# A change to a kernel

A Trainium2 kernel in raw Bass. Each change is traced through the code before it is run; then its result is given, and at the end why.

## The inputs

The reference program's inputs, by name, type and shape:

~~~text
x: float32 [1250, 512]
src: int32 [40000]
dst: int32 [40000]
L0_gnn_w_self: float32 [512, 512]
L0_gnn_w_neigh: float32 [512, 512]
L0_gnn_bias: float32 [512]
L0_gnn_gamma: float32 [512]
L0_gnn_beta: float32 [512]
L0_mix_w_qkv: float32 [512, 1536]
L0_mix_proj_mat: float32 [8, 64, 64]
L0_mix_w_proj: float32 [512, 512]
L0_mix_b_proj: float32 [512]
L0_ffn_ln_scale: float32 [512]
L0_ffn_ln_bias: float32 [512]
L0_ffn_shared_in_w: float32 [2048, 512]
L0_ffn_shared_out_w: float32 [512, 1024]
L0_ffn_shared_out_b: float32 [512]
L0_ffn_expert_in_w: float32 [2048, 512]
L0_ffn_expert_out_weight: float32 [8, 512, 1024]
L0_ffn_expert_out_bias: float32 [8, 512]
L0_ffn_group_gate_w: float32 [2, 512]
L0_ffn_expert_gate_w: float32 [8, 512]
L0_ffn_group_bias: float32 [2]
L0_ffn_expert_bias: float32 [8]
~~~

## The kernel

This version passes the check below. Parts that the changes do not touch are left out, as marked.

~~~python
from contextlib import ExitStack
import numpy as np
import concourse.bass as bass
from concourse import mybir
F32 = mybir.dt.float32
F16 = mybir.dt.float16
I32 = mybir.dt.int32
ALU = mybir.AluOpType
ACT = mybir.ActivationFunctionType
AX = mybir.AxisListType
NODES = 1250
EDGES = 40000
DIM = 512
HEADS = 8
HD = DIM // HEADS
HID = 1024
EXP = 8
EPG = 4
P = 125
TILES = NODES // P
C = DIM // 128
J = HID // 128
PAIRS = HEADS // 2
ETILES = EDGES // P
BLK = 125
NBLK = NODES // BLK
SUB = 25
SUBS = BLK // SUB
NSUB = NODES // SUB
CH = 8
KEYS = SUB * TILES
ROUNDS = ETILES // CH
EXTRA = NBLK * ROUNDS
WIN = 12
WK = WIN * TILES
STEP, BACK = 4, 6
WS_OF = [min(max(STEP * k - BACK, 0), SUB - WIN) for k in range(CH)]
ITEMS = EXTRA + 1
FIX = NBLK - 1
KPH = 5
KTMP = 3
# ... lines 42 to 48 stand in the diff
RING = 4
KRING = 4
ROUND = 1.5 * 2.0 ** 23
EPS = 1e-5
WS = 256.0
HS = 16.0
NSLOT = 8
NSTG = 2
GROUPS = [(0, 4), (4, 4), (8, 2)]
MEANS = [(0, 1, 2), (3, 4, 5), (6, 7), (8, 9)] + [()] * 8
PARTS = [(0, 112), (112, P)]
U_V, U_PROJ, U_SELF, U_NEIGH = 0, 1, 2, 3
U_EIN, U_SIN, U_EXP = 4, 8, 12
U_SOUT = U_EXP + 2 * EXP
UNITS = U_SOUT + 2
TOPK = 2
ST = 128
NT = (TOPK * NODES - EXP) // ST + EXP + 1
NG = NT + 1
PACK = NT
ROWW = 2 * HID
def unit_needs(u):
    if u < NSLOT - 2:
        return None
    old = u - NSLOT
    for last, what in ((-1, ("q_mm", 3 * PAIRS)), (U_V, ("kv_mm", TILES)), (U_PROJ, ("pr_mm", TILES)), (U_NEIGH, ("gn_mm", TILES)), (U_EIN + 3, ("eh_mm", 2 * TILES)),
                       (U_SIN + 3, ("h_mm", 3 * J))):
        if old <= last:
            return what
    return "expert", (old - U_EXP) // 2
def build(nc, a, out):
    with ExitStack() as ctx:
        def sb(name, shape, dt=F32):
            return ctx.enter_context(nc.sbuf_tensor(name, shape, dt))
        def sem(name):
            return ctx.enter_context(nc.semaphore(name))
        PS = ctx.enter_context(nc.psum_tensor("banks", [128, 8, 512], F32))
        ps = [PS[:, i, :] for i in range(8)]
        x = sb("x", [P, TILES, DIM])
        xnf = sb("xn", [128, TILES, DIM])
        xn = xnf[0:P]
        xT = sb("xT", [128, 2, C, NODES], F16)
        nacc, nagg = 2 * NBLK * DIM, 2 * C * NODES
        big = sb("big", [128, nacc + nagg], F16)
        W = sb("W", [128, NSLOT, 2, 2048], F16)
        stg = sb("stg", [128, NSTG, 2048])
        aggacc = big[:, 0:nacc].bitcast(F32).rearrange("p (b d) -> p b d", b=NBLK)
        qphi = big[:, 0:2 * PAIRS * NODES].bitcast(F32).rearrange("p (r n) -> p r n", r=PAIRS)
        scr = big[:, nacc:nacc + nagg].bitcast(F32)
        aggT = big[:, nacc:nacc + nagg].rearrange("p (s c n) -> p s c n", s=2, c=C)
        hT = big[:, 0:2 * J * NODES].rearrange("p (s j n) -> p s j n", s=2, j=J)
# ... lines 100 to 102 left out
        ktmp = big[0:P, 1024:7 * 1024].bitcast(F32)
        stv = mscr[0:P, 2048:2048 + 2 * HEADS * (HD + 1)].rearrange("p (b n) -> p b n", b=2)
        hg = [mscr[:, 2048 + 1024 * z:3072 + 1024 * z].bitcast(F16) for z in range(2)]
        ysc = big[:, 0:2048].bitcast(F32)
        hrow = [big[0:P, 2048 * (z + 1):2048 * (z + 2)] for z in range(2)]
        xflat = xT[:, :, :, :].rearrange("p s c n -> p (s c n)")
        hgT = xflat[:, 0:2 * ROWW].rearrange("p (z s j n) -> p z s j n", z=2, s=2, j=J)
        yb = xflat[:, 2 * ROWW:2 * ROWW + 2 * DIM].bitcast(F32)
        yg = [xflat[0:P, 2 * ROWW + 2 * DIM * (k + 1):2 * ROWW + 2 * DIM * (k + 2)].bitcast(F32) for k in range(4)]
# ... lines 112 to 119 left out
        tri = sb("tri", [128, 128])
        one = sb("one", [128, 1])
        ones = sb("ones", [128, 128])
        projbd = big[:, 7 * 1024:8 * 1024].bitcast(F32).rearrange("p (r n) -> p r n", r=PAIRS)
        kvbd = sb("kvbd", [128, PAIRS, HD + 1])
        gcat = sb("gcat", [P, 4 * DIM])
        gam, bet = gcat[:, 0:DIM], gcat[:, DIM:2 * DIM]
        rows16 = sb("rows16", [2, DIM], F16)
        bproj = sb("bproj", [P, DIM])
        kph = [bproj[:, :]] + [mscr[0:P, DIM * z:DIM * (z + 1)] for z in range(KPH - 1)]
        ones16 = sb("ones16", [128, 128], F16)
        ob = sb("ob", [18, DIM])
# ... lines 132 to 140 left out
        gbuf = gcat[:, 2 * DIM:4 * DIM]
        rows = gbuf[0:2, 0:DIM]
# ... lines 143 to 146 left out
        seen = gbuf[:, n0 + n1 + n2:n0 + n1 + n2 + n3].rearrange("p (t n) -> p t n", t=TILES + 1)
        slotf = gbuf[:, 2 * DIM - 3 * TOPK * TILES:].rearrange("p (j k t) -> p j k t", j=3, k=TOPK)
        ident16 = sb("ident16", [128, 128], F16)
        nt8 = sb("nt8", [P, 2, EXP])
        sloti = sb("sloti", [P, 2, TOPK, TILES], I32)
        wch = sb("wch", [P, TOPK, TILES])
        tokid = sb("tokid", [P, TILES], I32)
        zero_i = sb("zero_i", [128, NG], I32)
        tokidx = sb("tokidx", [128, NG], I32)
        etab = sb("etab", [1, 2], I32)
        etabf = sb("etabf", [1, 6])
        cnt9 = sb("cnt9", [P, TILES, 18])
        etabs = sb("etabs", [P, 2 * EW + 2 * NBLK])
        KS = etabs[:, 0:2 * EW].rearrange("p (k n) -> p k n", k=2)
        keyT, srcP = KS[:, 0], KS[:, 1]
        cntT = etabs[0:18, :].bitcast(F16)[:, 0:NODES]
        ob16 = etabs[0:18, NODES // 2:NODES // 2 + DIM // 2].bitcast(F16)
        half16 = big[:, nacc:nacc + nagg]
        ring = [W[0:P, 4 + g, :, :].rearrange("p s n -> p (s n)") for g in range(2)]
        ring += [gcat[:, :].bitcast(F16), half16[0:P, 5400:5400 + CH * (KEYS + 128)]]
        mk0 = big[0:NBLK, 8 * 1024:8 * 1024 + 2 * EXTRA].bitcast(F32)
        mk1 = big[0:NBLK, 9 * 1024:9 * 1024 + 2 * EXTRA].bitcast(F32)
        oht = [b[:, 0:CH * KEYS].rearrange("p (a j b) -> p a j b", a=CH // 2, b=2) for b in ring]
        ohp = [b[:, CH * KEYS:CH * (KEYS + 128)].rearrange("p (a j b) -> p a j b", a=CH // 2, b=2) for b in ring]
        CT = [half16[:, z * NODES:(z + 1) * NODES].rearrange("p (t d) -> p t d", t=TILES) for z in range(2)]
        iotaK = half16[0:P, 9000:9000 + 2 * KEYS].rearrange("p (j b) -> p j b", b=2)
        iotaP = half16[0:P, 9500:9500 + 256].rearrange("p (j b) -> p j b", b=2)
        ohw = [b[:, 0:2 * CH * 128].rearrange("p (k j b) -> p k j b", k=CH, b=2) for b in ring]
        kr = [half16[0:P, 9760 + 2 * CH * z:9760 + 2 * CH * (z + 1)].rearrange("p (k n) -> p k n", k=2) for z in range(KRING)]
        krel = [half16[0:P, 9760 + 2 * CH * z:9760 + 2 * CH * z + CH] for z in range(KRING)]
        srel = [half16[0:P, 9760 + 2 * CH * z + CH:9760 + 2 * CH * (z + 1)] for z in range(KRING)]
        xs = W[0:P, 1:4, :, :].rearrange("p u s n -> p (u s n)")[:, 0:2 * TILES * DIM].rearrange("p (s t n) -> p s t n", s=2, t=TILES)
        first = sb("first", [1, NSUB], I32)
        tab = sb("tab", [1, 2 * ITEMS + 1], I32)
        cntacc = etabs[:, 2 * EW:2 * EW + NBLK]
# ... lines 182 to 188 stand in the diff
        names = ("ld_edges", "ld_x0", "ld_x1", "ld_x2", "ld_wk", "ld_wq", "ld_small", "ld_bd", "ld_bp", "bp_add",
                 "pool_const", "pool_bd", "pool_ch", "dve_ch", "act_ch",
                 "iota_rdy", "rng_T", "rng_S", "first_rdy", "vi_dg", "vi_bc", "vi_red", "vi_row", "ex_row", "ex_col", "ex_pre", "ex_sum", "tab_rdy",
                 "id_rdy", "sq_req", "sq_done", "xn_rdy", "xT_mm", "xT_h", "xT_rdy",
                 "wp_mm", "wp_h", "wp_rdy", "w_h", "w_rdy",
                 "key_rdy", "oh_rdy", "oh_used", "ct_rdy", "deg_mm", "xs_h", "xs_l", "agg_mm", "agg_ev",
                 "x_key", "x_oh", "x_used", "x_ct", "x_mm", "x_add",
                 "an_rdy", "aT_mm", "aT_h", "aT_rdy",
                 "k_mm", "kv_mm", "ring_free", "k_neg", "q_neg", "k_exp", "k_rel", "v_ev", "k_rdy", "kvacc_mm", "kvbd_rdy",
                 "q_mm", "q_exp", "q_rel", "q_rdy",
                 "at_mm", "at_z", "at_rdy", "tT_mm", "tT_h", "tT_rdy", "pr_mm", "pr_add",
                 "gn_mm", "gn_cp",
                 "y_rdy", "yT_mm", "yT_a", "yT_h", "yT_rdy", "gws_rdy", "b_rdy", "v_ones", "gate_mm", "gt_req", "gt_exp", "cnt_rdy", "cntT_mm", "cntT_ev",
                 "eh_mm", "eh_silu", "eh_f", "eh_h", "eh_l", "rt_sel", "rt_mm", "tok_zero", "etab_rdy", "slots_rdy", "tok_put", "tok_ld",
                 "g_rdy", "turned", "hg_h", "hg_l", "me_mm", "y_cp", "y_st",
                 "h_mm", "h_silu", "h_f", "h_h", "h_rdy", "so_mm", "so_add", "yg_use", "stored")
        S = {n: sem(n) for n in names}
        hr_st = [sem(f"hr_st{i}") for i in range(2)]
        g_in = [sem(f"g_in{i}") for i in range(2)]
        yg_in = [sem(f"yg_in{i}") for i in range(4)]
        stg_in = [sem(f"stg_in{i}") for i in range(NSTG)]
        block = ctx.enter_context(nc.Block())
        kvb = [ps[3], ps[5]]
        qb = [ps[0], ps[1], ps[2], ps[4]]
        turned = [PS[:, 4 + 2 * z:6 + 2 * z, :].rearrange("p b (j n) -> p (b j) n", n=ST) for z in range(2)]
        sobank = [ps[i] for i in (1, 2, 3, 4, 5, 6, 7, 0)]
        def kbank(t):
            return ps[2] if t < 6 and t % 2 == 0 else ps[6]
        def borders(eng):
            ends = []
            for z in range(2):
                four = eng.value_load(etab[0:1, z:z + 1], min_val=0, max_val=PACK ** 4 - 1)
                for k in range(4):
                    e = 4 * z + k
                    ends.append(eng.snap((four // PACK ** k) % PACK + 1, min_val=e + 1, max_val=NT - EXP + e + 1))
# ... lines 224 to 227 left out
        def _(sp):
# ... lines 229 to 242 left out
            for u in range(UNITS):
# ... lines 244 to 248 left out
                if u == 0:
# ... lines 250 to 253 left out
                    sp.dma_start(gbias[:, :], a["gbias"].to_broadcast([P, 10])).then_inc(S["ld_small"], 16)
                if u == 3:
                    sp.wait_ge(S["ring_free"], 1)
                    sp.dma_start(rows, a["gnn_bias"].to_broadcast([2, DIM])).then_inc(S["ld_small"], 16)
                    sp.dma_start(gam, a["gamma"].to_broadcast([P, DIM])).then_inc(S["ld_small"], 16)
                    sp.dma_start(bet, a["beta"].to_broadcast([P, DIM])).then_inc(S["ld_small"], 16)
# ... lines 260 to 266 left out
        def _(pool):
            n_ch = [0]
            def link(ins):
                n_ch[0] += 1
                ins.then_inc(S["pool_ch"], 1)
                pool.wait_ge(S["pool_ch"], n_ch[0])
# ... lines 273 to 279 left out
            g.iota(scr[0:P, 1024:1024 + NSUB + 1].bitcast(I32), pattern=[[SUB, NSUB + 1]], base=0, channel_multiplier=0).then_inc(S["iota_rdy"], 1)
            g.iota(scr[0:80, 1080:1084].bitcast(I32), pattern=[[1, 4]], base=0, channel_multiplier=4).then_inc(S["iota_rdy"], 1)
            g.iota(scr[0:16, 1088:1089].bitcast(I32), pattern=[[1, 1]], base=0, channel_multiplier=1).then_inc(S["iota_rdy"], 1)
            g.iota(items_io.bitcast(I32), pattern=[[1, EXTRA]], base=0, channel_multiplier=0).then_inc(S["iota_rdy"], 1)
            link(g.memset(tri[:, :], 0.0))
            link(g.memset(ones[:, :], 1.0))
            link(g.memset(one[:, :], 1.0))
            g.affine_select(out=tri[:, :], in_=tri[:, :], compare_op=ALU.is_ge, fill=1.0, base=0,
                            pattern=[[-1, 128]], channel_multiplier=1).then_inc(S["pool_const"], 1)
            g.memset(ones16[:, :], 1.0).then_inc(S["pool_const"], 1)
            for k0, k1, step in ((0, 2, 0), (2, 5, STEP * TILES), (5, CH, 0)):
                g.iota(wbase[:, :, 0, k0:k1].bitcast(I32), pattern=[[KEYS, NSUB], [step, k1 - k0]], base=WS_OF[k0] * TILES,
# ... lines 292 to 297 left out
            def rows_low(t):
                pool.wait_ge(S["xs_h"], t + 1)
                g.tensor_tensor(xs[:, 1, t, :], xn[:, t, :], xs[:, 0, t, :], ALU.subtract).then_inc(S["xs_l"], 1)
# ... lines 301 to 307 left out
            for t in range(TILES):
                for u in range(2):
                    n = 2 * t + u
                    pool.wait_ge(S["eh_h"], n + 1)
                    g.tensor_tensor(hrow[t % 2][:, HID + 512 * u:HID + 512 * (u + 1)], mscr[0:P, 1024 + 512 * u:1536 + 512 * u],
                                    hrow[t % 2][:, 512 * u:512 * (u + 1)], ALU.subtract).then_inc(S["eh_l"], 1)
# ... lines 314 to 325 left out
            for t0, nt in GROUPS:
                c0, w = t0 * P, nt * P
                for j in range(J):
                    pool.wait_ge(S["h_h"], n + 1)
                    g.tensor_tensor(hT[:, 1, j, c0:c0 + w], mscr[:, 1024 + 512 * (n % 2):1024 + 512 * (n % 2) + w],
                                    hT[:, 0, j, c0:c0 + w], ALU.subtract).then_inc(S["h_rdy"], 1)
# ... lines 332 to 361 left out
        def _(act):
# ... lines 363 to 391 left out
            def key_relu(t):
# ... lines 393 to 397 left out
                s.activation(ktmp[:, o + 512:o + 1024], kbank(t)[0:P, :], ACT.Relu, scale=1 / WS).then_inc(S["k_rel"], 1)
# ... lines 399 to 456 left out
            def counts_out(i, q):
                n = min(2, SUBS - 2 * q)
# ... lines 459 to 465 left out
            for g in range(NFIX):
                i, j = g // SUBS, g % SUBS
# ... lines 468 to 478 left out
                if g in FOLD_AT:
                    wp_high(FOLD_AT[g], ps[6])
            aggregate_out(FIX - 1)
            act.wait_ge(S["tab_rdy"], 1)
            items = act.value_load(tab[0:1, 2 * ITEMS:2 * ITEMS + 1], min_val=1, max_val=ITEMS)
            with act.Fori(0, items) as i:
                for q in range(3):
                    n = min(2, SUBS - 2 * q)
                    act.wait_ge(S["x_used"], i * SUBS + min(2 * q + 2, SUBS))
# ... lines 488 to 490 left out
            act.dma_start(bproj[:, :], a["b_proj"].to_broadcast([P, DIM])).then_inc(S["ld_bp"], 16)
# ... lines 492 to 496 left out
            for t0, nt in GROUPS:
                for r in range(PAIRS):
# ... lines 499 to 506 left out
                    for b in (range(3), range(3, NBLK))[n] if n < 2 else ():
# ... lines 508 to 639 left out
        def _(dve):
# ... lines 641 to 643 left out
            def link(ins):
                n_ch[0] += 1
                ins.then_inc(S["dve_ch"], 1)
                dve.wait_ge(S["dve_ch"], n_ch[0])
            def unit(u):
                dve.wait_ge(S["w_h"], u + 1)
                v.scalar_tensor_tensor(out=W[:, u % NSLOT, 1, :], in0=stg[:, u % NSTG, :], scalar=WS,
                                       in1=W[:, u % NSLOT, 0, :], op0=ALU.mult, op1=ALU.subtract).then_inc(S["w_rdy"], 1)
# ... lines 652 to 673 left out
            def scale_rows(t0, nt):
                rsqrt(5, mv[:, t0:t0 + nt, 1], EPS, t0, nt)
                for t in range(t0, t0 + nt):
                    v.tensor_scalar(xn[:, t, :], x[:, t, :], mv[:, t, 0:1], rs[:, 5, t:t + 1], ALU.subtract,
                                    ALU.mult).then_inc(S["xn_rdy"], 1)
            def xT_low(t):
                dve.wait_ge(S["xT_h"], t + 1)
                v.tensor_tensor(xT[:, 1, :, t * P:(t + 1) * P], ps[t % 2][:, 0:C * P].rearrange("p (c n) -> p c n", c=C),
                                xT[:, 0, :, t * P:(t + 1) * P], ALU.subtract).then_inc(S["xT_rdy"], 1)
            def wp_low(n, bank):
# ... lines 684 to 686 left out
                v.scalar_tensor_tensor(out=Wqp[:, 1, k // 4, :, sl], in0=bank.rearrange("p (c n) -> p c n", c=C), scalar=WS,
                                       in1=Wqp[:, 0, k // 4, :, sl], op0=ALU.mult, op1=ALU.subtract).then_inc(S["wp_rdy"], 1)
            def key_sum(t):
                o = 1024 * (t % KTMP)
                dve.wait_ge(S["k_exp"], t + 1)
                if t >= KPH:
                    dve.wait_ge(S["kvacc_mm"], t - KPH + 1)
                elif t:
                    dve.wait_ge(S["xs_l"], t)
                v.scalar_tensor_tensor(out=kph[t % KPH], in0=ktmp[:, o:o + 512], scalar=1.0, in1=ktmp[:, o + 512:o + 1024],
                                       op0=ALU.mult, op1=ALU.add).then_inc(S["k_rdy"], 1)
# ... lines 698 to 720 left out
            key_sum(0)
            key_sum(1)
            xT_low(6)
            xT_low(7)
            key_sum(2)
            key_sum(3)
# ... lines 727 to 729 left out
            key_sum(4)
# ... lines 731 to 737 left out
            v.tensor_reduce(tmin, dn3, AX.X, ALU.min)
            link(v.tensor_reduce(tmax, dn3, AX.X, ALU.max))
            dve.wait_ge(S["iota_rdy"], 10)
            base = scr[0:80, 1120:1120 + NSUB + 1]
            tnum, tnum1, bnum = scr[0:80, 1180:1184], scr[0:80, 1184:1188], scr[0:NBLK, 2645:2646]
            link(v.tensor_copy(base, scr[0:80, 1024:1024 + NSUB + 1].bitcast(I32)))
# ... lines 744 to 746 left out
            v.tensor_copy(bnum, scr[0:NBLK, 1088:1089].bitcast(I32))
            at = base[:, 0:NSUB].unsqueeze(2).to_broadcast([80, NSUB, 4])
            past = base[:, 1:NSUB + 1].unsqueeze(2).to_broadcast([80, NSUB, 4])
            meets, under = (scr[0:80, o:o + 4 * NSUB].rearrange("p (b q) -> p b q", b=NSUB) for o in (2050, 2256))
            big_t = 1024.0
            link(v.tensor_tensor(meets, tmax.unsqueeze(1).to_broadcast([80, NSUB, 4]), at, ALU.is_ge))
            link(v.tensor_tensor(under, tmin.unsqueeze(1).to_broadcast([80, NSUB, 4]), past, ALU.is_lt))
            link(v.tensor_tensor(meets, meets, under, ALU.mult))
            link(v.tensor_scalar(tnum1, tnum, -1.0, big_t, ALU.mult, ALU.add))
            link(v.tensor_tensor(under, meets, tnum1.unsqueeze(1).to_broadcast([80, NSUB, 4]), ALU.mult))
            link(v.tensor_reduce(scr[0:80, 2460:2460 + NSUB], under, AX.X, ALU.max))
            link(v.tensor_scalar(tnum1, tnum, 1.0, None, ALU.add))
            link(v.tensor_tensor(under, meets, tnum1.unsqueeze(1).to_broadcast([80, NSUB, 4]), ALU.mult))
            v.memset(keep[:, 0:1], 0.0)
            v.tensor_reduce(scr[0:80, 2520:2520 + NSUB], under, AX.X, ALU.max).then_inc(S["rng_T"], 1)
            key_sum(5)
# ... lines 763 to 768 left out
            dve.wait_ge(S["rng_T"], 2)
            lohi = scr[0:NSUB, 2600:2604]
            link(v.tensor_reduce(lohi[:, 0:1], ps[4][0:NSUB, 0:80], AX.X, ALU.max))
            link(v.tensor_reduce(lohi[:, 1:2], ps[0][0:NSUB, 0:80], AX.X, ALU.max))
            link(v.tensor_scalar(lohi[:, 0:1], lohi[:, 0:1], -1.0, big_t, ALU.mult, ALU.add))
            link(v.tensor_scalar(lohi[:, 0:1], lohi[:, 0:1], float(ETILES), None, ALU.min))
            link(v.tensor_tensor(lohi[:, 2:3], lohi[:, 1:2], lohi[:, 0:1], ALU.subtract))
            link(v.tensor_scalar(lohi[:, 2:3], lohi[:, 2:3], 1.0, CH - 1 - (CH - 1) / 2, ALU.max, ALU.add))
            link(v.tensor_scalar(lohi[:, 2:3], lohi[:, 2:3], 1.0 / CH, ROUND, ALU.mult, ALU.add))
            v.tensor_scalar(lohi[:, 2:3], lohi[:, 2:3], -ROUND, None, ALU.add).then_inc(S["rng_S"], 1)
            key_sum(6)
            dve.wait_ge(S["rng_S"], 2)
            rounds, again = scr[0:1, 2610:2610 + NBLK], scr[0:1, 2620:2620 + NBLK]
            v.tensor_copy(first[0:1, :], ps[4][0:1, 0:NSUB]).then_inc(S["first_rdy"], 1)
            v.tensor_reduce(rounds, ps[4][0:1, 64:64 + NSUB].rearrange("p (b j) -> p b j", j=SUBS), AX.X, ALU.max).then_inc(S["ex_row"], 1)
            def start_of(g):
                return dve.value_load(first[0:1, g:g + 1], min_val=0, max_val=ETILES)
            def keys(g, k0):
                v.tensor_tensor(kr[g % KRING], KS[:, :, bass.ds(k0, CH)], wbase[:, g], ALU.subtract).then_inc(S["key_rdy"], 1)
            def windows(g):
                every = [P, CH, 128, 2]
                return v.tensor_tensor(ohw[g % RING], iotaP.unsqueeze(1).to_broadcast(every),
                                       kr[g % KRING].rearrange("p k (a b) -> p (k a) b", b=2).unsqueeze(2).to_broadcast(every), ALU.is_equal)
            def onehots(z, k):
                wide = [P, CH // 2, KEYS, 2]
                v.tensor_tensor(oht[z % RING], iotaK.unsqueeze(1).to_broadcast(wide),
                                krel[k].rearrange("p (a b) -> p a b", b=2).unsqueeze(2).to_broadcast(wide), ALU.is_equal)
                wide = [P, CH // 2, 128, 2]
                return v.tensor_tensor(ohp[z % RING], iotaP.unsqueeze(1).to_broadcast(wide),
                                       srel[k].rearrange("p (a b) -> p a b", b=2).unsqueeze(2).to_broadcast(wide), ALU.is_equal)
            def outside():
                w, lo, hi = (scr[0:80, o:o + 4 * NSUB].rearrange("p (b q) -> p b q", b=NSUB) for o in (2700, 2900, 3100))
                tnum4 = scr[0:80, 1188:1192]
                dve.wait_ge(S["vi_bc"], 1)
                link(v.tensor_scalar(tnum4, tnum, float(STEP), -float(BACK), ALU.mult, ALU.add))
# ... lines 804 to 810 stand in the diff
                link(v.scalar_tensor_tensor(out=hi, in0=hi, scalar=float(WIN - 1), in1=lo, op0=ALU.is_gt, op1=ALU.max))
                link(v.tensor_tensor(hi, hi, meets, ALU.mult))
# ... lines 813 to 819 stand in the diff
            def extras_masks():
                sx, se = scr[0:NBLK, 2630:2631], scr[0:NBLK, 2631:2632]
# ... lines 822 to 828 stand in the diff
                link(v.tensor_scalar(m0, io, sx, None, ALU.is_ge))
                link(v.tensor_scalar(m1, io, se, None, ALU.is_lt))
                link(v.tensor_tensor(m0, m0, m1, ALU.mult))
                link(v.tensor_scalar(m1, io, sv, 1.0, ALU.subtract, ALU.add))
                link(v.tensor_tensor(m1, m1, m0, ALU.mult))
                v.tensor_scalar(m0, m0, bnum, None, ALU.mult).then_inc(S["ex_sum"], 1)
            def extras_table():
# ... lines 836 to 843 stand in the diff
            dve.wait_ge(S["first_rdy"], 1)
            keys(0, start_of(0))
            k0 = start_of(1)
            v.tensor_scalar(scr[0:NSUB, 2700:2700 + NSUB], ident[0:NSUB, 0:NSUB], lohi[:, 0:1], float(STEP), ALU.mult, ALU.mult).then_inc(S["vi_dg"], 1)
            for g in range(NFIX):
                if g >= RING:
                    dve.wait_ge(S["oh_used"], g - RING + 1)
                if g + 1 < NFIX:
                    if g + 1 >= KRING:
                        dve.wait_ge(S["oh_rdy"], g + 2 - KRING)
                    keys(g + 1, k0)
                if g + 2 < NFIX:
# ... lines 856 to 874 stand in the diff
                if g - 4 in FOLD_AT:
                    wp_low(FOLD_AT[g - 4], ps[6])
            v.memset(aggacc[0:BLK, FIX, :], 0.0).then_inc(S["x_add"], 1)
            v.memset(vkeep[:, :], 1.0)
            v.memset(cntacc[:, :], 0.0).then_inc(S["x_add"], 1)
            items = dve.value_load(tab[0:1, 2 * ITEMS:2 * ITEMS + 1], min_val=1, max_val=ITEMS)
            with dve.Fori(0, items) as i:
                r = dve.value_load(tab[0:1, bass.ds(i, 1)], min_val=0, max_val=ROUNDS - 1)
                b = dve.value_load(tab[0:1, bass.ds(i + ITEMS, 1)], min_val=0, max_val=NBLK - 1)
                for j in range(SUBS):
                    lo = dve.value_load(first[0:1, bass.ds(b * SUBS + j, 1)], min_val=0, max_val=ETILES)
                    k0 = dve.snap(lo + r * CH, min_val=0, max_val=EW - CH)
                    rel = dve.snap(b * SUBS + j, min_val=0, max_val=NSUB - 1)
                    if j >= RING:
                        dve.wait_ge(S["x_used"], i * SUBS + (j - RING + 1))
                    else:
                        dve.wait_ge(S["oh_used"], NFIX - RING + 1 + j)
                    if j >= 2:
                        dve.wait_ge(S["x_oh"], i * SUBS + (j - 1))
                    else:
                        dve.wait_ge(S["oh_rdy"], NFIX)
                    v.tensor_tensor(srel[j % 2], srcP[:, bass.ds(k0, CH)], wbase[:, 0, 1, 0:1].to_broadcast([P, CH]), ALU.add)
                    v.tensor_tensor(krel[j % 2], keyT[:, bass.ds(k0, CH)], wbase[:, bass.ds(rel, 1), 0, 0].to_broadcast([P, CH]),
                                    ALU.subtract).then_inc(S["x_key"], 1)
                    dve.wait_ge(S["x_key"], i * SUBS + (j + 1))
                    onehots(NFIX + j, j % 2).then_inc(S["x_oh"], 1)
                dve.wait_ge(S["x_mm"], i + 1)
                dve.wait_ge(S["agg_ev"], FIX)
                v.tensor_tensor(vkeep[:, bass.ds(b, 1)], vkeep[:, bass.ds(b, 1)], keep[0:P, bass.ds(r, 1)], ALU.mult)
                v.scalar_tensor_tensor(out=aggacc[0:BLK, bass.ds(b, 1), :], in0=aggacc[0:BLK, bass.ds(b, 1), :], scalar=keep[0:BLK, bass.ds(r, 1)],
                                       in1=ps[5][0:BLK, :].unsqueeze(1), op0=ALU.mult, op1=ALU.add).then_inc(S["x_add"], 1)
                v.tensor_tensor(cntacc[:, bass.ds(b, 1)], cntacc[:, bass.ds(b, 1)], kvb[0][0:BLK, 420:421], ALU.add).then_inc(S["x_add"], 1)
                dve.wait_ge(S["x_add"], i * 2 + 2 + 2)
            dve.wait_ge(S["deg_mm"], FIX)
            link(v.tensor_tensor(vkeep[:, 0:FIX], kvb[0][0:BLK, 400:400 + FIX], vkeep[:, 0:FIX], ALU.mult))
            link(v.tensor_tensor(cntacc[:, 0:FIX], vkeep[:, 0:FIX], cntacc[:, 0:FIX], ALU.add))
            v.memset(tab[0:1, 0:1], 0).then_inc(S["ring_free"], 1)
            link(v.tensor_scalar(cntacc[:, :], cntacc[:, :], 1.0, None, ALU.max))
            link(v.reciprocal(cntacc[:, :], cntacc[:, :]))
            for b in range(NBLK):
                v.tensor_scalar(aggacc[0:BLK, b, :], aggacc[0:BLK, b, :], cntacc[:, b:b + 1], None, ALU.mult).then_inc(S["an_rdy"], 1)
            def means_T(b):
                dve.wait_ge(S["aT_h"], b + 1)
                v.tensor_tensor(aggT[:, 1, :, b * BLK:(b + 1) * BLK], ps[6 + b % 2][:, 0:C * BLK].rearrange("p (c n) -> p c n", c=C),
                                aggT[:, 0, :, b * BLK:(b + 1) * BLK], ALU.subtract).then_inc(S["aT_rdy"], 1)
            for b in range(NBLK):
# ... lines 921 to 934 left out
            def att(t):
                for h in range(2):
# ... lines 937 to 939 left out
                    v.reciprocal(rs[:, 6 + t % 2, 4 * h:4 * h + 4].unsqueeze(2), pa[:, :, HD:HD + 1]).then_inc(S["at_z"], 1)
                for h in range(2):
# ... lines 942 to 946 left out
                    v.tensor_tensor(attn(t).rearrange("p z (r h n) -> p (z r) h n", r=2, h=2)[:, :, h], pa[:, :, 0:HD],
                                    zz.unsqueeze(2).to_broadcast([P, PAIRS, HD]), ALU.mult).then_inc(S["at_rdy"], 1)
            def attT_low(t):
                dve.wait_ge(S["tT_h"], t + 1)
                v.tensor_tensor(attT(t)[:, 1], ps[6 + t % 2][:, 0:C * P].rearrange("p (c n) -> p c n", c=C), attT(t)[:, 0],
                                ALU.subtract).then_inc(S["tT_rdy"], 1)
# ... lines 953 to 957 left out
            def bias_rows():
                dve.wait_ge(S["ld_small"], 16 * 8)
                link(v.tensor_scalar(rows16[:, :], rows, WS, None, ALU.mult))
                link(v.scalar_tensor_tensor(out=rows, in0=rows, scalar=WS, in1=rows16[:, :], op0=ALU.mult, op1=ALU.subtract))
                link(v.tensor_scalar(rows, rows, ident[0:2, 1:2], None, ALU.mult))
                v.scalar_tensor_tensor(out=rows16[:, :], in0=rows16[:, :], scalar=ident[0:2, 0:1], in1=rows, op0=ALU.mult, op1=ALU.add).then_inc(S["b_rdy"], 1)
            def late_constants():
                link(v.tensor_scalar(gws[:, :, 0], gw[:, :, :], WS, None, ALU.mult))
                v.scalar_tensor_tensor(out=gws[:, :, 1], in0=gw[:, :, :], scalar=WS, in1=gws[:, :, 0], op0=ALU.mult,
                                       op1=ALU.subtract).then_inc(S["gws_rdy"], 1)
                dve.wait_ge(S["tab_rdy"], 1)
                link(v.tensor_scalar(lowm[:, :], tri[0:18, 9:10], -1.0, 1.0, ALU.mult, ALU.add))
                link(v.tensor_scalar(ob16, ob[:, :], WS, None, ALU.mult))
                link(v.scalar_tensor_tensor(out=ob[:, :], in0=ob[:, :], scalar=WS, in1=ob16, op0=ALU.mult, op1=ALU.subtract))
                link(v.tensor_scalar(ob[:, :], ob[:, :], lowm[:, :], None, ALU.mult))
                v.scalar_tensor_tensor(out=ob16, in0=ob16, scalar=tri[0:18, 9:10], in1=ob[:, :], op0=ALU.mult, op1=ALU.add)
# ... lines 974 to 985 left out
            def gnn_norm(t0, nt, between=(), units=False):
# ... lines 987 to 989 left out
                for t in ts:
                    ins = v.scalar_tensor_tensor(out=xn[:, t, :], in0=xn[:, t, :], scalar=mv[:, t, 0:1], in1=gam[:, :],
                                                 op0=ALU.subtract, op1=ALU.mult)
# ... lines 993 to 999 left out
            def ffn_norm(t0, nt):
# ... lines 1001 to 1011 left out
                for t in ts:
                    v.tensor_scalar(xn[:, t, :], x[:, t, :], mv[:, t, 0:1], rs[:, 5, t:t + 1], ALU.subtract, ALU.mult).then_inc(S["y_rdy"], 1)
            def yT_low(n):
# ... lines 1015 to 1017 left out
                v.tensor_tensor(xT[:, 1, c, t0 * P:t0 * P + w], ysc[:, o:o + w], xT[:, 0, c, t0 * P:t0 * P + w],
                                ALU.subtract).then_inc(S["yT_rdy"], 1)
# ... lines 1020 to 1056 left out
            link(v.scalar_tensor_tensor(out=L[:, :, :], in0=logits[:, :, 1], scalar=1 / WS,
                                        in1=gbias[:, :].unsqueeze(1).to_broadcast([P, TILES, 10]), op0=ALU.mult, op1=ALU.add))
# ... lines 1059 to 1062 left out
            def bc(ap):
                return ap.to_broadcast([P, TILES, EPG])
# ... lines 1065 to 1071 left out
            link(v.tensor_reduce(mx, G(3), AX.X, ALU.max))
            v.tensor_tensor(G(0), G(3), bc(mx), ALU.subtract).then_inc(S["gt_req"], 1)
            dve.wait_ge(S["gt_exp"], 1)
            link(v.tensor_reduce(mx, G(1), AX.X, ALU.add))
# ... lines 1076 to 1084 left out
            for k, (mxk, oh) in enumerate(((gt[:, 8, :, 0:1], 9), (gt[:, 8, :, 1:2], 10))):
                link(v.tensor_reduce(mxk, G(7), AX.X, ALU.max))
                link(v.tensor_tensor(G(11), G(7), bc(mxk), ALU.is_equal))
                link(v.tensor_tensor(G(11), G(11), G(6), ALU.mult))
                link(v.tensor_reduce(gt[:, 12, :, 0:1], G(11), AX.X, ALU.max))
# ... lines 1090 to 1104 left out
            def route():
# ... lines 1106 to 1129 left out
                link(v.tensor_tensor(slot8[:, :, :], slot8[:, :, :], nt8[:, 0, :].unsqueeze(1).to_broadcast([P, TILES, EXP]), ALU.add))
                for k in range(TOPK):
                    link(v.tensor_tensor(pick[:, k], pick[:, k], slot8[:, :, :], ALU.mult))
                link(v.tensor_reduce(slotf[:, 0], pick[:, :, :, :], AX.X, ALU.add))
# ... lines 1134 to 1194 left out
        def _(pe):
            te = nc.tensor
            def split3(dst, lhs, rhs, n, first, last, between=None):
                for c in range(n):
                    for k, (sl, sr) in enumerate(((0, 0), (0, 1), (1, 0))):
                        ins = te.matmul(dst, lhs(sl, c), rhs(sr, c), start=(first and c == 0 and k == 0),
# ... lines 1201 to 1204 left out
            def add_bias(dst):
                te.matmul(dst, ones16[0:2, 0:P], rows16[:, :], start=True, stop=False)
            def unitv(u):
                return lambda s, c: W[:, (u + c // 4) % NSLOT, s, (c % 4) * 512:(c % 4) * 512 + 512]
            def turn_x(t):
# ... lines 1210 to 1212 left out
                for c in range(C):
                    ins = te.transpose(ps[t % 2][:, c * P:(c + 1) * P], xn[:, t, c * 128:(c + 1) * 128], ident[0:P, 0:P])
                ins.then_inc(S["xT_mm"], 1)
            def fold(n, bank):
                k = (n + 4) % 8
                for c in range(C):
                    ins = te.matmul(bank[:, c * 128:(c + 1) * 128], wqk[:, n, c * 128:(c + 1) * 128], projbd[:, k % 4, :],
                                    start=True, stop=True)
                ins.then_inc(S["wp_mm"], 1)
            def count(q, h, z, ready):
                for a in range(CH // 2):
                    for b in range(2):
                        ins = te.matmul(ps[q][:, h * KEYS:(h + 1) * KEYS], ohp[z][:, a, :, b], oht[z][:, a, :, b],
                                        start=(a == 0 and b == 0), stop=(a == CH // 2 - 1 and b == 1))
                ins.then_inc(ready, 1)
            def count_windows(q, h, z):
                for k in range(CH):
                    o = h * KEYS + WS_OF[k] * TILES
                    ins = te.matmul(ps[q][:, o:o + WK], ohw[z][:, CH // 2 + k // 2, :, k % 2], ohw[z][:, k // 2, 0:WK, k % 2],
                                    start=(h == 0 and k == 0), stop=(k == CH - 1), skip_group_check=True)
                ins.then_inc(S["oh_used"], 1)
            def spread(z, ts=range(TILES), deg=None):
                for t in ts:
                    if deg is not None:
                        one_col = te.matmul(kvb[0][0:BLK, 400 + deg:401 + deg], CT[z][0:P, t, :], ones16[0:P, 0:1], start=False,
# ... lines 1238 to 1240 left out
                    for s in range(2):
                        ins = te.matmul(ps[4 + z][0:BLK, :], CT[z][0:P, t, :], xs[:, s, t, :], start=(t == 0 and s == 0), stop=(t == TILES - 1 and s == 1))
# ... lines 1243 to 1245 left out
            def kvacc(t):
# ... lines 1247 to 1250 left out
                for r in range(PAIRS):
                    for h in range(2):
                        q = slice(HD * h, HD * h + HD)
                        n = 2 * r + h
                        ins = te.matmul(kvb[0][q, r * (HD + 1):(r + 1) * (HD + 1)], kph[t % KPH][:, n * HD:(n + 1) * HD], scr_v(t)[:, n, :],
                                        start=(t == 0 and r == 0), stop=(t == TILES - 1), skip_group_check=True, tile_position=(0, HD * h))
                ins.then_inc(S["kvacc_mm"], 1)
            def keys_mm(t):
# ... lines 1259 to 1261 left out
                elif t >= 6:
                    pe.wait_ge(S["k_rel"], t)
                elif t >= 2:
                    pe.wait_ge(S["k_rel"], t - 1)
# ... lines 1266 to 1274 left out
            for k in range(WARM):
                te.matmul(ps[5][:, 0:128], ident[:, :], tri[:, :], start=True, stop=True)
# ... lines 1277 to 1279 left out
            pe.wait_ge(S["ld_bd"], 16 * 2)
            fold(0, ps[2])
            fold(1, ps[7])
            fold(2, ps[3])
            fold(3, ps[6])
            turn_x(2)
            turn_x(3)
            keys_mm(0)
            keys_mm(1)
            keys_mm(2)
            turn_x(4)
            turn_x(5)
            keys_mm(3)
            turn_x(6)
            turn_x(7)
            keys_mm(4)
            turn_x(8)
            turn_x(9)
            keys_mm(5)
            values_mm(0)
            keys_mm(6)
            kvacc(0)
            values_mm(1)
            pe.wait_ge(S["rng_T"], 1)
            te.transpose(ps[4][0:NSUB, 0:80], scr[0:80, 2460:2460 + NSUB], ident[0:80, 0:80])
            te.transpose(ps[0][0:NSUB, 0:80], scr[0:80, 2520:2520 + NSUB], ident[0:80, 0:80]).then_inc(S["rng_T"], 1)
            keys_mm(7)
            kvacc(1)
            pe.wait_ge(S["rng_S"], 1)
            te.matmul(ps[4][0:1, 0:NSUB], scr[0:NSUB, 2600:2601], ident[0:NSUB, 0:NSUB], start=True, stop=True)
            te.matmul(ps[4][0:1, 64:64 + NSUB], scr[0:NSUB, 2602:2603], ident[0:NSUB, 0:NSUB], start=True, stop=True).then_inc(S["rng_S"], 1)
            values_mm(2)
            keys_mm(8)
            kvacc(2)
            pe.wait_ge(S["pool_const"], 5)
# ... lines 1315 to 1321 stand in the diff
                i, j = g // SUBS, g % SUBS
# ... lines 1323 to 1350 stand in the diff
                    if j == SUBS - 1:
                        part.then_inc(S["agg_mm"], 1)
                if g in KEY_AT:
                    keys_mm(KEY_AT[g])
                if g in VAL_AT:
                    values_mm(VAL_AT[g])
                if g == 0:
                    kvacc(3)
# ... lines 1359 to 1365 stand in the diff
                    fold(FOLD_AT[g], ps[6])
            items = pe.value_load(tab[0:1, 2 * ITEMS:2 * ITEMS + 1], min_val=1, max_val=ITEMS)
            pe.wait_ge(S["ct_rdy"], 3 * FIX)
            pe.wait_ge(S["agg_ev"], FIX - 2)
            spread((FIX - 1) % 2, deg=FIX - 1).then_inc(S["agg_mm"], 1)
            pe.wait_ge(S["agg_ev"], FIX - 1)
            with pe.Fori(0, items) as i:
                for j in range(SUBS):
                    pe.wait_ge(S["x_oh"], i * SUBS + (j + 1))
                    count(j // 2, j % 2, (NFIX + j) % RING, S["x_used"])
                pe.wait_ge(S["x_ct"], i * 3 + 3)
                pe.wait_ge(S["x_add"], i * 2 + 2)
                spread(1)
                for t in range(TILES):
                    ins = te.matmul(kvb[0][0:BLK, 420:421], CT[1][0:P, t, :], ones16[0:P, 0:1], start=(t == 0), stop=(t == TILES - 1))
                ins.then_inc(S["x_mm"], 1)
            def means_T(b):
                pe.wait_ge(S["an_rdy"], b + 1)
                if b >= 2:
                    pe.wait_ge(S["aT_rdy"], b - 1)
                for c in range(C):
                    ins = te.transpose(ps[6 + b % 2][:, c * BLK:(c + 1) * BLK], aggacc[0:BLK, b, c * 128:(c + 1) * 128], ident[0:BLK, 0:BLK])
                ins.then_inc(S["aT_mm"], 1)
            pe.wait_ge(S["wp_rdy"], 8)
            n = 0
            for t0, nt in GROUPS:
                for r in range(PAIRS):
                    if n >= 4:
                        pe.wait_ge(S["q_rel"], n - 3)
                    split3(qb[n % 4][:, 0:nt * P], lambda s, c: Wqp[:, s, 0, c, r * 128:(r + 1) * 128],
                           lambda s, c: xT[:, s, c, t0 * P:(t0 + nt) * P], C, True, True).then_inc(S["q_mm"], 1)
                    for b in MEANS[n]:
                        means_T(b)
                    n += 1
            pe.wait_ge(S["kvbd_rdy"], 1)
            def att(t):
# ... lines 1402 to 1408 left out
                for r in range(PAIRS):
                    for h in range(2):
                        q = slice(HD * h, HD * h + HD)
                        ins = te.matmul(ps[2 * (t % 2) + h][0:P, r * (HD + 1):(r + 1) * (HD + 1)], qphi[q, r, t * P:(t + 1) * P], kvbd[q, r, :],
                                        start=True, stop=True, tile_position=(HD * h, 0))
                ins.then_inc(S["at_mm"], 1)
            def att_turn(t):
# ... lines 1416 to 1418 left out
                for c in range(C):
                    ins = te.transpose(ps[6 + t % 2][:, c * P:(c + 1) * P], attn(t)[:, c // 2, (c % 2) * 128:(c % 2) * 128 + 128],
# ... lines 1421 to 1442 left out
            def yT(n):
# ... lines 1444 to 1447 left out
                for t in range(t0, t0 + nt):
                    ins = te.transpose(ps[6 + n % 2][:, (t - t0) * P:(t - t0 + 1) * P], xn[:, t, c * 128:(c + 1) * 128], ident[0:P, 0:P])
                ins.then_inc(S["yT_mm"], 1)
            def gate(n):
                t, c, part = n // (2 * C), n // 2 % C, n % 2
                w = 20 - 10 * part
                ins = te.matmul(ps[5][0:P, 20 * t:20 * t + w], xl(t)(part, c), gws[:, c].rearrange("p s n -> p (s n)")[:, 0:w],
# ... lines 1455 to 1473 left out
            pe.wait_ge(S["aT_rdy"], NBLK)
# ... lines 1475 to 1499 left out
            for t in range(4, TILES):
                hid_e(t, gates=t == 4)
                if t == 8:
                    pe.wait_ge(S["rt_sel"], 1)
                    sel = cnt9[:, :, 0:EXP]
                    te.matmul(ps[4][0:P, 0:EXP * TILES], tri[0:P, 0:P], sel, start=True, stop=True)
                    te.matmul(ps[4][0:P, EXP * TILES:2 * EXP * TILES], ones[0:P, 0:P], sel, start=True, stop=True).then_inc(S["rt_mm"], 1)
            for z, (t0, nt) in enumerate(GROUPS):
                for t in range(t0, t0 + nt):
                    ins = te.transpose(ps[5 + z][0:18, (t - t0) * P:(t - t0 + 1) * P], cnt9[:, t, :], ident[0:P, 0:P])
# ... lines 1510 to 1525 left out
            def turn(rows):
                for s in range(2):
                    for j in range(J):
                        ins = te.matmul(turned[s][:, j, :], rows(s * HID + j * 128), ident16[:, :], start=True, stop=True)
# ... lines 1530 to 1560 left out
            for t in range(TILES):
# ... lines 1562 to 1569 left out
                te.matmul(d, cntT[:, t * P:(t + 1) * P], ob16, start=True, stop=False)
                split3(d, lambda s, c: hT[:, s, c, t * P:(t + 1) * P], unitv(U_SOUT), J, False, True).then_inc(S["so_mm"], 1)
def arrays(x, src, dst, L0_gnn_w_self, L0_gnn_w_neigh, L0_gnn_bias, L0_gnn_gamma, L0_gnn_beta, L0_mix_w_qkv,
# ... lines 1573 to 1581 left out
    u = units(qkv[:, 2 * DIM:]) + units(np.asarray(L0_mix_w_proj))
# ... lines 1583 to 1590 left out
    return {
        "x": np.asarray(x), "dst": np.asarray(dst),
        "dstT": np.reshape(np.asarray(dst), (ETILES, P)).T, "srcT": np.reshape(np.asarray(src), (ETILES, P)).T,
        "wqkT": rows(qkv[:, 0:2 * DIM].T), "proj_mat": np.asarray(L0_mix_proj_mat),
        "gnn_bias": np.reshape(np.asarray(L0_gnn_bias), (1, DIM)), "b_proj": np.reshape(np.asarray(L0_mix_b_proj), (1, DIM)),
        "gamma": np.reshape(np.asarray(L0_gnn_gamma), (1, DIM)), "beta": np.reshape(np.asarray(L0_gnn_beta), (1, DIM)),
        "ob": np.concatenate([np.asarray(L0_ffn_expert_out_bias), np.reshape(np.asarray(L0_ffn_shared_out_b), (1, DIM))], 0),
# ... lines 1598 to 1601 left out
def kernel(**inputs):
# ... lines 1603 to 1610 left out
    out = nc.dram_tensor("out_x", (NODES, DIM), F32, kind="ExternalOutput").ap()
# ... lines 1612 to 1614 left out
~~~

## The check

Each version is built for the chip and then run in the instruction-level simulator with its race detector on. The run must end, and the outputs must be finite and agree with the reference within bounds. A version can fail by a data race, a semaphore race, a deadlock, NaN or inf, wrong values, a read of memory that it has not written, or a refusal by the build. The simulator fills memory that was never written with NaN and refuses most reads of bytes that still belong to an earlier tile.

## Change 1, to the kernel above

~~~diff
--- before.py
+++ after.py
@@ -42,7 +42,7 @@
 WARM = 14
 KEY_AT = {1: 9}
 VAL_AT = {0: 4, 1: 5, 2: 6, 3: 7, 4: 8, 12: 9}
-FOLD_AT = {12: 4, 15: 5, 18: 6, 21: 7}
+FOLD_AT = {14: 4, 16: 5, 18: 6, 21: 7}
 LATER = (4, 6)
 NFIX = FIX * SUBS
 EW = ETILES + CH * (ROUNDS + 1)
@@ -182,7 +182,7 @@
         vkeep = etabs[:, 2 * EW + NBLK:2 * EW + 2 * NBLK]
         keep = sb("keep", [128, ROUNDS])
         wbase = scr[0:P, 1250:1250 + 2 * CH * NSUB].rearrange("p (g k n) -> p g k n", g=NSUB, k=2)
-        items_io = big[0:NBLK, 0:2 * EXTRA].bitcast(F32)
+        items_io = gcat[0:NBLK, 3 * DIM:3 * DIM + EXTRA]
         h_rows = nc.dram_tensor("h_rows", (NODES, ROWW), F16).ap()
         y_rows = nc.dram_tensor("y_rows", ((NT + 1) * ST, DIM), F32).ap()
         tok_of = nc.dram_tensor("tok_of", (NG * ST, 1), I32).ap()
@@ -804,7 +804,7 @@
                 v.tensor_tensor(lo, tmin.unsqueeze(1).to_broadcast([80, NSUB, 4]), at, ALU.subtract)
                 v.tensor_tensor(hi, tmax.unsqueeze(1).to_broadcast([80, NSUB, 4]), at, ALU.subtract)
                 link(v.tensor_tensor(w, tnum4.unsqueeze(1).to_broadcast([80, NSUB, 4]),
-                                     ps[4][0:80, 128:128 + NSUB].unsqueeze(2).to_broadcast([80, NSUB, 4]), ALU.subtract))
+                                     ps[5][0:80, 128:128 + NSUB].unsqueeze(2).to_broadcast([80, NSUB, 4]), ALU.subtract))
                 link(v.tensor_scalar(w, w, 0.0, float(SUB - WIN), ALU.max, ALU.min))
                 v.scalar_tensor_tensor(out=lo, in0=lo, scalar=0.0, in1=w, op0=ALU.max, op1=ALU.is_lt)
                 link(v.scalar_tensor_tensor(out=hi, in0=hi, scalar=float(SUB - 1), in1=w, op0=ALU.min, op1=ALU.subtract))
@@ -813,7 +813,7 @@
                 v.tensor_reduce(scr[0:80, 2460:2460 + NSUB], hi, AX.X, ALU.max).then_inc(S["vi_red"], 1)
             def outside_rows():
                 dve.wait_ge(S["vi_row"], 1)
-                link(v.tensor_reduce(again, ps[4][0:1, 192:192 + NSUB].rearrange("p (b j) -> p b j", j=SUBS), AX.X, ALU.max))
+                link(v.tensor_reduce(again, ps[5][0:1, 192:192 + NSUB].rearrange("p (b j) -> p b j", j=SUBS), AX.X, ALU.max))
                 link(v.tensor_scalar(again, again, 1.0, None, ALU.min))
                 link(v.memset(again[:, FIX:], 0.0))
                 v.scalar_tensor_tensor(out=rounds, in0=rounds, scalar=-1.0, in1=again, op0=ALU.add, op1=ALU.add).then_inc(S["ex_row"], 1)
@@ -822,7 +822,7 @@
                 io, sv = items_io, scr[0:NBLK, 2646:2647]
                 m0, m1 = mk0, mk1
                 dve.wait_ge(S["ex_pre"], 1)
-                link(v.tensor_copy(sx, ps[4][0:NBLK, 0:1]))
+                link(v.tensor_copy(sx, ps[5][0:NBLK, 0:1]))
                 link(v.tensor_tensor(se, sx, scr[0:NBLK, 2632:2633], ALU.add))
                 link(v.tensor_tensor(sv, sx, scr[0:NBLK, 2633:2634], ALU.add))
                 link(v.tensor_copy(io, io.bitcast(I32)))
@@ -836,8 +836,8 @@
                 dve.wait_ge(S["ex_sum"], 2)
                 v.memset(tab[0:1, 0:1], 0)
                 v.memset(tab[0:1, ITEMS:ITEMS + 1], NBLK - 1)
-                v.tensor_copy(tab[0:1, 1:ITEMS], ps[5][0:1, 0:EXTRA])
-                v.tensor_copy(tab[0:1, ITEMS + 1:2 * ITEMS], ps[4][0:1, 0:EXTRA])
+                v.tensor_copy(tab[0:1, 1:ITEMS], ps[6][0:1, 0:EXTRA])
+                v.tensor_copy(tab[0:1, ITEMS + 1:2 * ITEMS], ps[5][0:1, 0:EXTRA])
                 link(v.tensor_reduce(scr[0:1, 2640:2641], rounds, AX.X, ALU.add))
                 v.tensor_scalar(tab[0:1, 2 * ITEMS:2 * ITEMS + 1], scr[0:1, 2640:2641], 1.0, None, ALU.add).then_inc(S["tab_rdy"], 1)
             dve.wait_ge(S["pool_const"], 5)
@@ -856,19 +856,19 @@
                     k0 = start_of(g + 2)
                 dve.wait_ge(S["key_rdy"], g + 1)
                 windows(g).then_inc(S["oh_rdy"], 1)
-                if g == 0:
-                    key_sum(7)
+                if g < 2:
+                    key_sum(7 + g)
+                if g == 2:
                     outside()
-                if g == 1:
+                if g == 5:
                     dve.wait_ge(S["ex_row"], 1)
                     outside_rows()
-                    key_sum(8)
-                if g == 2:
+                if g == 7:
                     dve.wait_ge(S["ex_col"], 1)
-                    v.tensor_copy(scr[0:NBLK, 2632:2634], ps[4][0:NBLK, 0:2]).then_inc(S["ex_col"], 1)
-                if g == 3:
+                    v.tensor_copy(scr[0:NBLK, 2632:2634], ps[5][0:NBLK, 0:2]).then_inc(S["ex_col"], 1)
+                if g == 9:
                     extras_masks()
-                if g == 4:
+                if g == 11:
                     extras_table()
                 if g - 4 in KEY_AT:
                     key_sum(KEY_AT[g - 4])
@@ -1315,7 +1315,7 @@
             pe.wait_ge(S["first_rdy"], 1)
             pe.wait_ge(S["ex_row"], 1)
             pe.wait_ge(S["vi_dg"], 1)
-            te.matmul(ps[4][0:80, 128:128 + NSUB], ones[0:NSUB, 0:80], scr[0:NSUB, 2700:2700 + NSUB], start=True, stop=True).then_inc(S["vi_bc"], 1)
+            te.matmul(ps[5][0:80, 128:128 + NSUB], ones[0:NSUB, 0:80], scr[0:NSUB, 2700:2700 + NSUB], start=True, stop=True).then_inc(S["vi_bc"], 1)
             values_mm(3)
             pe.wait_ge(S["xT_rdy"], TILES)
             for g in range(NFIX):
@@ -1323,28 +1323,29 @@
                 pe.wait_ge(S["oh_rdy"], g + 1)
                 if i and j % 2 == 0:
                     pe.wait_ge(S["ct_rdy"], 3 * (i - 1) + j // 2 + 1)
-                if g == 5:
-                    pe.wait_ge(S["tab_rdy"], 1)
                 count_windows(j // 2, j % 2, g % RING)
-                if g == 1:
+                if g == 4:
                     pe.wait_ge(S["vi_red"], 1)
-                    te.matmul(ps[4][0:1, 192:192 + NSUB], ones[0:80, 0:1], scr[0:80, 2460:2460 + NSUB], start=True, stop=True).then_inc(S["vi_row"], 1)
-                if g == 2:
+                    te.matmul(ps[5][0:1, 192:192 + NSUB], ones[0:80, 0:1], scr[0:80, 2460:2460 + NSUB], start=True, stop=True).then_inc(S["vi_row"], 1)
+                if g == 6:
                     pe.wait_ge(S["ex_row"], 2)
-                    te.matmul(ps[4][0:NBLK, 0:1], scr[0:1, 2610:2610 + NBLK], one[0:1, 0:1], start=True, stop=True)
-                    te.matmul(ps[4][0:NBLK, 1:2], scr[0:1, 2620:2620 + NBLK], one[0:1, 0:1], start=True, stop=True).then_inc(S["ex_col"], 1)
-                if g == 3:
+                    te.matmul(ps[5][0:NBLK, 0:1], scr[0:1, 2610:2610 + NBLK], one[0:1, 0:1], start=True, stop=True)
+                    te.matmul(ps[5][0:NBLK, 1:2], scr[0:1, 2620:2620 + NBLK], one[0:1, 0:1], start=True, stop=True).then_inc(S["ex_col"], 1)
+                if g == 8:
                     pe.wait_ge(S["ex_col"], 2)
-                    te.matmul(ps[4][0:NBLK, 0:1], tri[0:NBLK, 0:NBLK], scr[0:NBLK, 2632:2633], start=True, stop=True).then_inc(S["ex_pre"], 1)
-                if g == 4:
+                    te.matmul(ps[5][0:NBLK, 0:1], tri[0:NBLK, 0:NBLK], scr[0:NBLK, 2632:2633], start=True, stop=True).then_inc(S["ex_pre"], 1)
+                if g == 10:
                     pe.wait_ge(S["ex_sum"], 1)
-                    te.matmul(ps[5][0:1, 0:EXTRA], ones[0:NBLK, 0:1], mk1, start=True, stop=True)
-                    te.matmul(ps[4][0:1, 0:EXTRA], ones[0:NBLK, 0:1], mk0, start=True, stop=True).then_inc(S["ex_sum"], 1)
+                    pe.wait_ge(S["k_rel"], TILES)
+                    te.matmul(ps[6][0:1, 0:EXTRA], ones[0:NBLK, 0:1], mk1, start=True, stop=True)
+                    te.matmul(ps[5][0:1, 0:EXTRA], ones[0:NBLK, 0:1], mk0, start=True, stop=True).then_inc(S["ex_sum"], 1)
                 if i:
                     if j == 0:
                         pe.wait_ge(S["ct_rdy"], 3 * i)
                         if i == 1:
                             pe.wait_ge(S["xs_l"], TILES)
+                        if i == 2:
+                            pe.wait_ge(S["tab_rdy"], 1)
                         if i >= 3:
                             pe.wait_ge(S["agg_ev"], i - 2)
                     part = spread((i - 1) % 2, range(2 * j, 2 * j + 2), i - 1)
@@ -1359,7 +1360,7 @@
                 if g - 1 in VAL_AT:
                     kvacc(VAL_AT[g - 1])
                 if g in FOLD_AT:
-                    if g == 12:
+                    if FOLD_AT[g] == 4:
                         pe.wait_ge(S["ld_wq"], 16)
                         pe.wait_ge(S["k_rel"], TILES)
                     pe.wait_ge(S["wp_rdy"], FOLD_AT[g])
~~~

### Trace

1. The hunks, in order.
- FOLD_AT moves folds 4 and 5 to g=14 and g=16.
- items_io moves from big f16 0:800 to gcat columns 1536:1936, partitions 0:10.
- outside() reads ps[5] instead of ps[4]; outside_rows and extras_masks do the same.
- extras_table reads ps[6] and ps[5] instead of ps[5] and ps[4].
- DVE trips: key_sum(7) and key_sum(8) at g=0,1; outside at 2; outside_rows at 5; the ex_col copy at 7; masks at 9; table at 11.
- PE: vi_bc goes into ps[5]. The small matmuls move to g=4,6,8,10. The tab_rdy wait moves from g=5 to i=2,j=0. A k_rel wait is added at g=10.
- The ld_wq/k_rel condition is now FOLD_AT[g]==4.

2. Sizes: ETILES=320, ROUNDS=40, EXTRA=400, ITEMS=401, NSUB=50, FIX=9, NFIX=45, KEYS=250. items_io ends at 1936 of 2048 columns. Does ring[2], which is gcat as f16, cover it? `ohw` takes f16 0:2048, columns 0:1024. `oht`/`ohp` take 8*378=3024 f16, columns 0:1512. Both stop below 1536. `rows`, `gam` and `bet` load only after ring_free. The Pool iota writes items_io, and DVE reads it after `iota_rdy` 10. The other gbuf views with printed uses belong to routing. Early users in omitted lines are not visible.

3. Would the old items_io place have mattered? aggacc block 0 is f16 0:1024, evacuated after g=9, so the move removes that overlap. mk0 (f16 8192:8992) is in block 8 and mk1 (9216:10016) in block 9. Block 8 is aggregated after the loop, and block 9 is memset after it. PE's reads of both end before `ex_sum` 2, which DVE awaits at g=11.

4. The semaphore chain by trips.
- DVE g=2: waits vi_bc 1, sent by PE before its loop; emits vi_red.
- PE g=4: waits vi_red, emits vi_row.
- DVE g=5: windows(5) needs oh_used 2; then vi_row; emits ex_row 2.
- PE g=6: needs oh_rdy 7, from DVE g=6; then ex_row 2; emits ex_col 1.
- DVE g=7 raises ex_col to 2. PE g=8 awaits it and emits ex_pre.
- DVE g=9: masks, ex_sum 1. PE g=10: oh_rdy 11, ex_sum 1, then ex_sum 2.
- DVE g=11: oh_used 8 for windows, ex_sum 2, tab_rdy 1. PE g=10 then passes the tab_rdy wait.

Each DVE trip comes before the trip PE stands on, or needs only counts PE has already issued. No cycle appears.

5. Does k_rel >= 10 at g=10 hold up? keys_mm(9) is issued at PE g=1. DVE key_sum(9), at g=5, waits, of ACT's counts, only `k_exp` 10 yet reads the Relu half of ktmp. The Relu must therefore precede that count, and DVE g=9 comes later still. The wait can be met, and it orders ps[6] after the last key read.

6. Bank 5. spread(0) fills ps[4] during g=5..9, and spread(1) starts on ps[5] at g=10, behind tab_rdy. DVE reads of ps[5] are released in turn: outside by vi_red, outside_rows by ex_row 2, the copy by ex_col 2, masks by ex_sum 1, table by tab_rdy. Every next PE write stands behind its count. The bank of values_mm is left out. In the old order values_mm(8) ran at g=4 after ps[5] had been filled for the table and before tab_rdy was awaited, so t=8 does not use ps[5]. values_mm(3) cannot be settled from print.

7. Bank 6. The table read ends before tab_rdy; the next fold is at g=14. fold(5) at g=16 waits wp_rdy 5, from DVE trip 18. windows(18) needs oh_used 15, and PE has issued 17 counts. fold(6) at 18 needs trip 20 (oh_used 17, issued 19). fold(7) at 21 needs trip 22 (oh_used 19, issued 22). ACT's wp_high(4) at its g=14 follows fold(4). No deadlock shows.

8. Longer-lived scratch. CT[0] is scr fp32 0:625 and CT[1] is 625:1250. `base` (1120:1171), `tnum` (1180:1184) and `tnum4` (1188:1192) lie in CT[1]. counts_out for i=1 first needs counts from g=5 on, which need windows issued after outside; the reads in outside are followed by linked instructions. `bnum` and columns 2600:2650 end at f16 5300, below ring[3] at 5400. wbase is 1250:2050. tmin and tmax have their address in omitted lines, so whether CT[0] meets them is not shown.

9. Does ring[3] meet outside's temporaries? ohw[3] is fp32 2700:3724; w, lo, hi are 2700:3300. outside at g=2 precedes windows(3). All writes to w, lo, hi are completed by a link. Only the last `tensor_reduce` of hi is unlinked, and windows(3) overwrites hi with no wait on vi_red (waits at g=3: oh_rdy 1, key_rdy 4). Before, outside_rows' vi_row wait at g=1 ordered this.

10. Is that a race? It is write-after-read on one VectorE queue. The Trainium skill's PSUM page gives this queue as strict FIFO, and the VectorE page measures staleness for read-after-write only; keys(4) also stands between the two. The values should be right. The code does wait explicitly on its own oh_rdy before reusing kr, which leaves some doubt about how strictly the detector treats such a pair.

11. key_sum(8) at g=1 waits kvacc_mm 4, from kvacc(3) at PE g=0; key_sum(9) at g=5 waits 5, from PE g=1. ex_row, ex_col and ex_sum counts keep their meaning.

12. Forecast: the chain is met without a cycle, and both banks are handed over by counts. The riskiest new access is windows(3) over hi. It is held by VectorE queue order and by the links inside outside(), while `pe.wait_ge(S["tab_rdy"], 1)` closes the ps[5] handover. A pass is expected, with a data race as the main alternative.

Verdict before the run: it passes the check (chance of passing: 66 in 100).

### Result

The version failed with a data race.

~~~text
RaceCondition: Single-core race (core 0)
WRITE(big) without proper synchronization with prior op READ(big) which is DVE instruction #118, but this WRITE is only synchronized with DVE instructions through #117.
Prior Instruction I-2139 : DVE TensorReduce wait:S[dve_ch]>=41 out=[dt.float32@big_set+7580:[[10120, 80], [1, 50]]] in=[dt.float32@big_set+8220:[[10120, 80], [4, 50], [1, 4]]] op=AluOpType.max axis=AxisListType.X  update:S[vi_red]++1
Current Instruction I-2156 : DVE TensorTensor wait:S[key_rdy]>=4 out=[dt.float16@big_set+15640:[[20240, 125], [1, 2048]]] in=[dt.float16@big_set+19740:[[20240, 125], [0, 8], [1, 256]], dt.float16@big_set+20048:[[20240, 125], [2, 8], [0, 128], [1, 2]]] op=AluOpType.is_equal  update:S[oh_rdy]++1
~~~

## Trying a fix

Step 9 found it. Instruction #118, I-2139, is the reduce of `hi` (offset 8220, scr 3100) that updates `vi_red`; I-2156 is `windows(3)`, writing ring[3] from f16 5400 (offset 15640) behind only `key_rdy` 4. VectorE must await `vi_red` 1 before that write.

~~~diff
--- before.py
+++ after.py
@@ -861,4 +861,5 @@
                 if g == 2:
                     outside()
+                    dve.wait_ge(S["vi_red"], 1)
                 if g == 5:
                     dve.wait_ge(S["ex_row"], 1)
~~~

The reduce raises `vi_red` itself, so the new wait can always be met, and it covers the read of `hi` before `windows(3)`. The count has one increment, and the PE wait at g=4 is unchanged. The remaining risk is a second race that this one hid: `tmin` and `tmax` now live past the first counts, at left-out addresses, and the bank of `values_mm(3)` is not printed. Chance of passing: 83 in 100.

The patched version passed the check.

The pass confirms that `dve.wait_ge(S["vi_red"], 1)` cures the reported race; no second race showed. The patched version was not run on a chip. "only `key_rdy` 4" is inexact: trip 3 also waits for `oh_rdy` 1. The addresses of `tmin` and `tmax` and the bank of `values_mm(3)` stand in left-out lines, so for them the pass is the only evidence here.

## Why change 1 failed

The rule comes from the message: a VectorE compute read needs proper synchronization, a wait or an explicit drain that covers it, before the same engine overwrites the bytes. Before the change `outside_rows()` ran at g=1, and its `vi_row` wait followed PE's `vi_red` wait, so the reduce was known to be complete before `windows(3)`.

A chip would probably be unharmed (not run). The Trainium skill's VectorE page measures stale data for read-after-write and says that one intervening DVE op removes it; `keys(4)` intervenes here, but this case is a write-after-read.

The trace in hindsight. Step 9 found the exact pair, the bytes and the lost `vi_row` wait, and step 10 set it aside. It counted on VectorE's strict FIFO order and left open how the detector treats such a pair. Issue order is not completion. The code showed the convention: `dve.wait_ge(S["oh_rdy"], g + 2 - KRING)` stands before `keys(g + 1, k0)`, so that `windows` has finished reading a `kr` buffer before the same engine overwrites it. `keys(4)` between the reduce and `windows(3)` adds no wait for the reduce.

Step 12 leans on the links inside `outside()`, but every one precedes the reduce, so none reports its completion. Step 6 rested the exclusion of bank 5 for `values_mm(8)` on the old issue order, although a wait inside that function, not printed, could have served as well. The ring and fold counts in steps 4 and 7 recount correctly.

To carry over. When a scratch computation moves to a later trip of a buffer ring, check that its last unlinked reader is covered by a wait or an explicit drain before the same engine's next write to those bytes. For this race detector, VectorE queue order alone does not supply that edge.
